# A change to a kernel

A Trainium2 kernel in raw Bass. Each change is traced through the code before it is run; then its result is given, and at the end why.

## The inputs

From the reference program:

~~~python
kernel_name = 'mk_conv_seq_d1_conv_nhwc512_r2_ec8667'
_drawn_inputs = setup_inputs
def setup_inputs(seed: int=0):
    np.random.seed(seed)
    _w = jnp.asarray
    def _rec_inputs():
        import jax
        import jax.numpy as jnp
        _gk = jax.random.key(seed)
        x = -0.000125 + 0.9999 * jax.random.normal(jax.random.fold_in(_gk, 1), (16, 32, 32, 256), jnp.float32)
        return x
    x = _rec_inputs()
    def _L0_conv_setup():
        import jax, jax.numpy as jnp
        import numpy as np
        C = 256
        def _maxpool2x2(x):
            B, H, W, Cc = x.shape
            return x.reshape(B, H // 2, 2, W // 2, 2, Cc).max(axis=(2, 4))
        key = jax.random.key(seed)
        ks = jax.random.split(key, 6)
        x = jax.random.normal(ks[0], (16, 32, 32, C), dtype=jnp.float32)
        s = lambda k, i, o: jax.random.normal(k, (i, o), dtype=jnp.float32) / np.sqrt(i)
        W_theta = s(ks[1], C, C // 8)
        W_phi = s(ks[2], C, C // 8)
        W_g = s(ks[3], C, C // 2)
        W_o = s(ks[4], C // 2, C)
        gamma = jnp.float32(0.7)
        return {'x': x, 'W_theta': W_theta, 'W_phi': W_phi, 'W_g': W_g, 'W_o': W_o, 'gamma': gamma}
    _L0_conv_all = _L0_conv_setup()
    _L0_conv_in = {k: v for k, v in _L0_conv_all.items() if k in ('W_theta', 'W_phi', 'W_g', 'W_o', 'gamma')}
    del _L0_conv_all
    return {'x': x, 'L0_conv_W_theta': _L0_conv_in['W_theta'], 'L0_conv_W_phi': _L0_conv_in['W_phi'], 'L0_conv_W_g': _L0_conv_in['W_g'], 'L0_conv_W_o': _L0_conv_in['W_o'], 'L0_conv_gamma': _L0_conv_in['gamma']}
def setup_inputs(seed=0):
    import zlib
    import numpy as np
    out = dict(_drawn_inputs(seed))
    spreads = {}
    factors = {}
    for name, (base, spread) in spreads.items():
        noise = np.random.default_rng([zlib.crc32(name.encode()), seed]).standard_normal(out[name].shape)
        drawn = base * np.exp(spread * noise) if base else spread * noise
        out[name] = jnp.asarray(drawn.astype(out[name].dtype))
    for name, factor in factors.items():
        out[name] = (out[name] * factor).astype(out[name].dtype)
    return out
~~~

## The kernel

This version passes the check below.

~~~python
import concourse.bass as bass
from concourse import mybir
from contextlib import ExitStack
B, H, W, C = 16, 32, 32, 256
P = 128
DK = C // 8
DV = C // 2
Q = H * W
NK = Q // 4
WIN = 4
TILES = Q // P
CC = C // P
KC = NK // P
HALF = Q // 2
HT = TILES // 2
THETA = 3 * DK
STACK = THETA + 2
GW = C + 2
PROJ = P + DV
WARM = 8
def nonlocal_block(nc, xt, xn, w_proj, w_out, out):
    f32, f32r = mybir.dt.float32, mybir.dt.float32r
    ALU = mybir.AluOpType
    ACT = mybir.ActivationFunctionType
    AX = mybir.AxisListType
    ctx = ExitStack()
    with ctx:
        def sb(name, shape, dt=f32):
            return ctx.enter_context(nc.sbuf_tensor(name, shape, dt))
        def bank(name):
            return ctx.enter_context(nc.psum_tensor(name, [P, HALF], f32))
        def sem(name):
            return ctx.enter_context(nc.semaphore(name))
        ident = sb("ident", [P, P])
        w_sb = sb("w_sb", [P, CC, PROJ])
        w_hi, w_lo = sb("w_hi", [P, CC, PROJ], f32r), sb("w_lo", [P, CC, PROJ], f32r)
        wo_sb, w_og = sb("wo_sb", [P, C + 1]), sb("w_og", [P, C])
        wo_hi, wo_lo = sb("wo_hi", [P, C], f32r), sb("wo_lo", [P, C], f32r)
        x_t = sb("x_t", [P, 2, 2, CC, HALF])
        x_hi, x_lo = sb("x_hi", [P, 2, 2, CC, HALF], f32r), sb("x_lo", [P, 2, 2, CC, HALF], f32r)
        x_n = sb("x_n", [P, 2, 2, HT, C])
        y_sb = sb("y_sb", [P, 2, HT, C])
        theta = sb("theta", [P, 3, Q], f32r)
        phi = sb("phi", [P, 3, NK], f32r)
        g_max = sb("g_max", [P, NK])
        g_hi, g_lo = sb("g_hi", [P, NK], f32r), sb("g_lo", [P, NK], f32r)
        G_hi, G_lo = sb("G_hi", [P, 3, KC, GW], f32r), sb("G_lo", [P, 3, KC, GW], f32r)
        neg_parts = sb("neg_parts", [P, P])
        neg_hi, neg_lo = sb("neg_hi", [TILES, P], f32r), sb("neg_lo", [TILES, P], f32r)
        e_sb = sb("e_sb", [P, 4, HALF])
        e_hi, e_lo = sb("e_hi", [P, 2, 4, HALF], f32r), sb("e_lo", [P, 2, 4, HALF], f32r)
        r_sum = sb("r_sum", [P, TILES])
        proj = [bank("proj0"), bank("proj1")]
        score = [bank("score0"), bank("score1")]
        shift = [bank("shift0"), bank("shift1")]
        outb = [bank("out0"), bank("out1")]
        neg_bank = score[1]
        phi_max = outb[1][THETA:P, 0:NK]
        LAST = B - 1
        def value_bank(i, h):
            return shift[h] if i < 2 else proj[h]
        def mix_bank(i):
            return outb[0] if i < 2 else proj[0] if i == LAST else score[0]
        def out_bank(i, t):
            if i >= LAST - 1:
                return (outb[0], outb[1], shift[0], shift[1])[t % 4]
            if i == LAST - 2:
                return (outb[0], outb[1], proj[0])[t % 3]
            return shift[t - 2] if t in (2, 3) else outb[t % 2]
        def shift_bank(i, n):
            if i == LAST:
                return (score[0], score[1], proj[1], score[0])[n]
            return shift[n % 2]
        w_in, wo_in, warm_ready = sem("w_in"), sem("wo_in"), sem("warm_ready")
        x0_in = sem("x0_in")
        xt_in = [[sem(f"xt_in{s}{h}") for h in range(2)] for s in range(2)]
        xn_in = [[sem(f"xn_in{s}{h}") for h in range(2)] for s in range(2)]
        neg_in = [sem(f"neg_in{s}") for s in range(3)]
        y_out = [sem(f"y_out{h}") for h in range(2)]
        fixed_ready, ident_zero, ident_ready = sem("fixed_ready"), sem("ident_zero"), sem("ident_ready")
        w_hi_ready, w_lo_ready = sem("w_hi_ready"), sem("w_lo_ready")
        wog_ready, wo_hi_ready, wo_lo_ready = sem("wog_ready"), sem("wo_hi_ready"), sem("wo_lo_ready")
        x0_hi_ready = [sem(f"x0_hi_ready{c}") for c in range(CC)]
        x0_lo_ready = sem("x0_lo_ready")
        x_hi_ready, x_lo_ready = sem("x_hi_ready"), sem("x_lo_ready")
        tp_ready, g_ready = sem("tp_ready"), sem("g_ready")
        theta_hi_ready, theta_lo_ready = sem("theta_hi_ready"), sem("theta_lo_ready")
        phi_pooled, phi_hi_ready, phi_lo_ready = sem("phi_pooled"), sem("phi_hi_ready"), sem("phi_lo_ready")
        g_pooled, g_hi_ready, g_lo_ready = sem("g_pooled"), sem("g_hi_ready"), sem("g_lo_ready")
        G_ready, G_hi_ready, G_lo_ready = sem("G_ready"), sem("G_hi_ready"), sem("G_lo_ready")
        score_ready, max_ready = sem("score_ready"), sem("max_ready")
        neg_hi_ready, neg_lo_ready = sem("neg_hi_ready"), sem("neg_lo_ready")
        neg_turned = sem("neg_turned")
        shifted_ready, e_ready, e_lo_ready = sem("shifted_ready"), sem("e_ready"), sem("e_lo_ready")
        out_ready, r_ready, y_ready = sem("out_ready"), sem("r_ready"), sem("y_ready")
        block = ctx.enter_context(nc.Block())
        def loads(i):
            return 16 * (i // 2 + 1)
        def loads_t(i, h):
            return loads(i) - 16 if i % 2 == 0 and h == 0 else loads(i)
        def neg_loads(i):
            return 32 * (i // 3 + 1)
        def max_row(i, r):
            return theta[THETA + r:THETA + r + 1, i % 3, :].bitcast(f32).rearrange("r (t n) -> r t n", t=TILES)
        def real(i):
            return 0 <= i < B
        @block.sync
        def _(sp):
            def load_t(i, h):
                if i >= 2:
                    sp.wait_ge(x_lo_ready, 2 * (i - 2) + h + 1)
                sp.dma_start(x_t[:, i % 2, h], xt[i, h]).then_inc(xt_in[i % 2][h], 16)
            def load_n(i, h):
                if i >= 2:
                    sp.wait_ge(y_ready, TILES * (i - 2) + HT * h + HT)
                sp.dma_start(x_n[:, i % 2, h], xn[i, h]).then_inc(xn_in[i % 2][h], 16)
            def max_into_stack(i):
                sp.wait_ge(neg_lo_ready, i + 1)
                sp.dma_start(max_row(i, 1), neg_lo[:, :].bitcast(f32)).then_inc(neg_in[i % 3], 16)
            def store(i, h):
                sp.wait_ge(y_ready, TILES * i + HT * h + HT)
                sp.dma_start(out[i, h], y_sb[:, h]).then_inc(y_out[h], 16)
            sp.dma_start(w_sb[:, :, :], w_proj).then_inc(w_in, 16)
            sp.dma_start(x_t[:, 0, 0], xt[0, 0]).then_inc(x0_in, 16)
            load_t(0, 1)
            sp.dma_start(wo_sb[:, :], w_out).then_inc(wo_in, 16)
            for i in (1, 2):
                for h in range(2):
                    load_t(i, h)
            for h in range(2):
                load_n(0, h)
            for h in range(2):
                load_t(3, h)
            max_into_stack(0)
            for s in range(2, LAST):
                a, b, d = s, s - 1, s - 2
                max_into_stack(b)
                for h in range(2):
                    if a + 2 < B:
                        load_t(a + 2, h)
                store(d, 0)
                for h in range(2):
                    load_n(b, h)
                store(d, 1)
            max_into_stack(LAST - 1)
            for h in range(2):
                load_n(LAST - 1, h)
            store(LAST - 2, 0)
            load_n(LAST, 0)
            max_into_stack(LAST)
            store(LAST - 2, 1)
            load_n(LAST, 1)
            store(LAST - 1, 0)
            store(LAST - 1, 1)
            store(LAST, 0)
            sp.wait_ge(y_ready, TILES * LAST + 6)
            sp.dma_start(out[LAST, 1, :, 0:2, :], y_sb[:, 1, 0:2, :]).then_inc(y_out[1], 16)
            sp.wait_ge(y_ready, TILES * LAST + 8)
            sp.dma_start(out[LAST, 1, :, 3:4, :], y_sb[:, 1, 3:4, :]).then_inc(y_out[1], 16)
            sp.wait_ge(y_out[0], 16 * B)
            sp.wait_ge(y_out[1], 16 * (B + 2))
        @block.tensor
        def _(pe):
            def first_project():
                for n, c in ((0, 0), (1, 0), (0, 1), (1, 1), (2, 1), (2, 0)):
                    if n == 0:
                        pe.wait_ge(x0_hi_ready[c], 1)
                        pe.wait_ge(w_hi_ready, 1)
                    elif n == 1:
                        pe.wait_ge(w_lo_ready, 1)
                    else:
                        pe.wait_ge(x0_lo_ready, 2 - c)
                    w, x = ((w_hi, x_hi), (w_lo, x_hi), (w_hi, x_lo))[n]
                    last = nc.tensor.matmul(proj[0][:, :], w[:, c, 0:P], x[:, 0, 0, c, :],
                                            start=(n == 0 and c == 0), stop=(n == 2 and c == 0))
                last.then_inc(tp_ready, 1)
            def project(i, h, cols, bank_, done):
                for c in range(CC):
                    for n, (w, x) in enumerate(((w_hi, x_hi), (w_lo, x_hi), (w_hi, x_lo))):
                        last = nc.tensor.matmul(bank_[:, :], w[:, c, cols:cols + P], x[:, i % 2, h, c, :],
                                                start=(c == 0 and n == 0), stop=(c == CC - 1 and n == 2))
                last.then_inc(done, 1)
            def theta_phi(i, h):
                if i in (1, 2):
                    pe.wait_ge(theta_lo_ready, 2 * (i - 1) + h + 1)
                    pe.wait_ge(phi_pooled, 2 * (i - 1) + h + 1)
                elif i > 2:
                    pe.wait_ge(g_pooled, 2 * (i - 1) + h + 1)
                if i == 0:
                    pe.wait_ge(x0_lo_ready, CC + 1)
                else:
                    pe.wait_ge(x_lo_ready, 2 * i + h + 1)
                project(i, h, 0, proj[h], tp_ready)
            def values(i, h):
                if i == 1:
                    pe.wait_ge(g_pooled, h + 1)
                elif i > 1:
                    pe.wait_ge(theta_lo_ready, 2 * i + h + 1)
                    pe.wait_ge(phi_pooled, 2 * i + h + 1)
                project(i, h, P, value_bank(i, h), g_ready)
            def scores(i, n):
                if n == 0:
                    pe.wait_ge(theta_lo_ready, 2 * i + 2)
                    pe.wait_ge(phi_lo_ready, i + 1)
                    if i == 1 or i == LAST:
                        pe.wait_ge(max_ready, 4 * (i - 1) + 3)
                    elif i > 1:
                        pe.wait_ge(G_lo_ready, i + 1)
                elif n == 1:
                    if i > 0:
                        pe.wait_ge(neg_lo_ready, i)
                else:
                    pe.wait_ge(max_ready, 4 * i + n - 1)
                for k in range(2):
                    t = 2 * n + k
                    last = nc.tensor.matmul(score[n % 2][:, NK * k:NK * (k + 1)],
                                            theta[0:THETA, i % 3, P * t:P * (t + 1)], phi[0:THETA, i % 3, :],
                                            start=(k == 0), stop=True, skip_group_check=True)
                last.then_inc(score_ready, 1)
            def turn_max(i):
                if i == 0:
                    pe.wait_ge(ident_ready, 1)
                    pe.wait_ge(fixed_ready, 4)
                pe.wait_ge(max_ready, 4 * i + 4)
                nc.tensor.transpose(neg_bank[:, 0:P], neg_parts[:, :], ident[:, :]).then_inc(neg_turned, 1)
            def mix(i):
                if i == 0:
                    pe.wait_ge(wo_lo_ready, 1)
                elif i == 1:
                    pe.wait_ge(G_lo_ready, 1)
                elif i == LAST:
                    pe.wait_ge(y_ready, TILES * (i - 2) + 6)
                else:
                    pe.wait_ge(max_ready, 4 * (i - 1) + 3)
                pe.wait_ge(g_hi_ready, i + 1)
                pe.wait_ge(g_lo_ready, i + 1)
                n = 0
                for k in range(KC):
                    cells = slice(P * k, P * (k + 1))
                    for g, w in ((g_hi, wo_hi), (g_hi, wo_lo), (g_lo, wo_hi)):
                        last = nc.tensor.matmul(mix_bank(i)[:, C * k:C * (k + 1)], g[:, cells], w[:, :],
                                                start=(n == 0), stop=(n % 3 == 2), skip_group_check=True)
                        n += 1
                last.then_inc(G_ready, 1)
            def shifted(i, n):
                h, k = divmod(n, KC)
                if n == 0:
                    pe.wait_ge(neg_in[i % 3], neg_loads(i))
                if i == LAST:
                    if n == 0:
                        pe.wait_ge(max_ready, 4 * i + 3)
                    elif n == 1:
                        pe.wait_ge(neg_lo_ready, i + 1)
                    elif n == 2:
                        pe.wait_ge(g_pooled, 2 * i + 2)
                    else:
                        pe.wait_ge(e_ready, 4 * i + 1)
                elif n >= 2:
                    pe.wait_ge(e_ready, 4 * i + n - 1)
                elif i == LAST - 1:
                    pe.wait_ge(e_ready, 4 * (i - 1) + n + 3)
                elif i > 0:
                    pe.wait_ge(y_ready, TILES * (i - 1) + 2 + n + 1)
                else:
                    pe.wait_ge(g_pooled, 2 + n + 1)
                nc.tensor.matmul(shift_bank(i, n)[:, :], phi[0:STACK, i % 3, P * k:P * (k + 1)],
                                 theta[0:STACK, i % 3, HALF * h:HALF * (h + 1)],
                                 start=True, stop=True).then_inc(shifted_ready, 1)
            def output(i, t):
                h, w = divmod(t, HT)
                if t == 0:
                    pe.wait_ge(G_lo_ready, max(i + 1, 2))
                if t == 1 and real(i + 2):
                    pe.wait_ge(phi_lo_ready, i + 3)
                if i == LAST:
                    pe.wait_ge(y_ready, TILES * i + t - 4 + 1)
                elif t < 2:
                    if i > 0:
                        pe.wait_ge(y_ready, TILES * (i - 1) + 6 + t + 1)
                elif i == LAST - 2 and t == 2:
                    pe.wait_ge(g_pooled, 2 * LAST + 1)
                elif i == LAST - 2:
                    pe.wait_ge(y_ready, TILES * i + t - 3 + 1)
                elif t < 4:
                    pe.wait_ge(e_ready, 4 * i + t + 1)
                elif i == LAST - 1:
                    pe.wait_ge(y_ready, TILES * i + t - 4 + 1)
                else:
                    pe.wait_ge(y_ready, TILES * i + (t - 4 if t < 6 else t - 2) + 1)
                cells = slice(P * w, P * (w + 1))
                n = 0
                for k in range(KC):
                    if w == 0:
                        pe.wait_ge(e_ready, 4 * i + KC * h + k + 1)
                    for e, G in ((e_hi, G_hi), (e_hi, G_lo), (e_lo, G_hi)):
                        if w == 0 and e is e_lo:
                            pe.wait_ge(e_lo_ready, 4 * i + KC * h + k + 1)
                        last = nc.tensor.matmul(out_bank(i, t)[:, 0:GW], e[:, i % 2, KC * h + k, cells], G[:, i % 3, k, :],
                                                start=(n == 0), stop=(n == 3 * KC - 1))
                        n += 1
                last.then_inc(out_ready, 1)
            def outputs(i, ts):
                for t in ts:
                    output(i, t)
            pe.wait_ge(warm_ready, 1)
            for n in range(WARM):
                nc.tensor.matmul(score[0][:, :], e_lo[:, 1, 3, 0:P], e_lo[:, 1, 3, :], start=True, stop=True)
            first_project()
            values(0, 0)
            theta_phi(0, 1)
            values(0, 1)
            theta_phi(1, 0)
            scores(0, 0)
            scores(0, 1)
            values(1, 0)
            scores(0, 2)
            scores(0, 3)
            theta_phi(1, 1)
            turn_max(0)
            values(1, 1)
            mix(0)
            theta_phi(2, 0)
            shifted(0, 0)
            scores(1, 0)
            shifted(0, 1)
            theta_phi(2, 1)
            mix(1)
            scores(1, 1)
            shifted(0, 2)
            values(2, 0)
            scores(1, 2)
            shifted(0, 3)
            values(2, 1)
            scores(1, 3)
            for s in range(2, B):
                a, b, d = s, s - 1, s - 2
                if s > 2:
                    for h in range(2):
                        theta_phi(a, h)
                        scores(b, h)
                        shifted(d, 2 + h)
                    for h in range(2):
                        values(a, h)
                        scores(b, 2 + h)
                if a < LAST:
                    outputs(d, (0, 1, 2))
                    turn_max(b)
                    outputs(d, (3, 4))
                    mix(a)
                    output(d, 5)
                    shifted(b, 0)
                    shifted(b, 1)
                    outputs(d, (6, 7))
            outputs(LAST - 2, (0, 1))
            turn_max(LAST - 1)
            scores(LAST, 0)
            outputs(LAST - 2, (2, 3))
            scores(LAST, 1)
            output(LAST - 2, 4)
            shifted(LAST - 1, 0)
            shifted(LAST - 1, 1)
            output(LAST - 2, 5)
            scores(LAST, 2)
            shifted(LAST - 1, 2)
            scores(LAST, 3)
            outputs(LAST - 2, (6, 7))
            shifted(LAST - 1, 3)
            turn_max(LAST)
            outputs(LAST - 1, (0, 1, 2, 3))
            shifted(LAST, 0)
            shifted(LAST, 1)
            shifted(LAST, 2)
            mix(LAST)
            output(LAST - 1, 4)
            shifted(LAST, 3)
            outputs(LAST - 1, (5, 6, 7))
            outputs(LAST, range(TILES))
        @block.scalar
        def _(act):
            def x_high(i, h):
                act.wait_ge(xt_in[i % 2][h], loads_t(i, h))
                if i >= 2:
                    act.wait_ge(g_ready, 2 * (i - 2) + h + 1)
                nc.scalar.copy(x_hi[:, i % 2, h], x_t[:, i % 2, h]).then_inc(x_hi_ready, 1)
            def first_x_high(c):
                act.wait_ge(x0_in, 16)
                nc.scalar.copy(x_hi[:, 0, 0, c, :], x_t[:, 0, 0, c, :]).then_inc(x0_hi_ready[c], 1)
            def theta_high(i, h):
                act.wait_ge(tp_ready, 2 * i + h + 1)
                nc.scalar.copy(theta[0:THETA, i % 3, HALF * h:HALF * (h + 1)],
                               proj[h][0:THETA, :]).then_inc(theta_hi_ready, 1)
            def phi_high(i):
                act.wait_ge(phi_pooled, 2 * i + 2)
                nc.scalar.copy(phi[0:DK, i % 3, :], phi_max)
                nc.scalar.copy(phi[DK:2 * DK, i % 3, :], phi_max).then_inc(phi_hi_ready, 1)
            def g_high(i):
                act.wait_ge(g_pooled, 2 * i + 2)
                if i > 0:
                    act.wait_ge(G_ready, i)
                nc.scalar.copy(g_hi[:, :], g_max[:, :]).then_inc(g_hi_ready, 1)
            def neg_high(i):
                act.wait_ge(neg_turned, i + 1)
                if i > 0:
                    act.wait_ge(neg_in[(i - 1) % 3], neg_loads(i - 1))
                nc.scalar.copy(neg_hi[:, :], neg_bank[0:TILES, 0:P]).then_inc(neg_hi_ready, 1)
                act.wait_ge(neg_hi_ready, i + 1)
                act.dma_start(max_row(i, 0), neg_hi[:, :].bitcast(f32)).then_inc(neg_in[i % 3], 16)
            def G_high(i):
                act.wait_ge(G_ready, i + 1)
                nc.scalar.copy(G_hi[:, i % 3, :, 0:C],
                               mix_bank(i)[:, :].rearrange("p (k c) -> p k c", k=KC)).then_inc(G_hi_ready, 1)
            def exps(i, n):
                h = n // KC
                act.wait_ge(shifted_ready, 4 * i + n + 1)
                if i >= 2:
                    act.wait_ge(out_ready, TILES * (i - 2) + HT * h + HT)
                nc.scalar.activation(e_hi[:, i % 2, n, :], shift_bank(i, n)[:, :], ACT.Exp)
                if i > 0:
                    act.wait_ge(e_lo_ready, 4 * (i - 1) + n + 1)
                nc.scalar.activation(e_sb[:, n, :], shift_bank(i, n)[:, :], ACT.Exp).then_inc(e_ready, 1)
            first_x_high(0)
            x_high(0, 1)
            theta_high(0, 0)
            x_high(1, 0)
            act.wait_ge(wog_ready, 1)
            nc.scalar.copy(wo_hi[:, :], w_og[:, :]).then_inc(wo_hi_ready, 1)
            x_high(1, 1)
            theta_high(0, 1)
            phi_high(0)
            x_high(2, 0)
            theta_high(1, 0)
            g_high(0)
            x_high(2, 1)
            theta_high(1, 1)
            neg_high(0)
            phi_high(1)
            G_high(0)
            g_high(1)
            theta_high(2, 0)
            exps(0, 0)
            exps(0, 1)
            theta_high(2, 1)
            G_high(1)
            phi_high(2)
            exps(0, 2)
            exps(0, 3)
            for s in range(2, B):
                a, b, d = s, s - 1, s - 2
                if s > 2:
                    for h in range(2):
                        theta_high(a, h)
                        exps(d, 2 + h)
                    phi_high(a)
                if a < LAST:
                    x_high(a + 1, 0)
                    x_high(a + 1, 1)
                if a < LAST:
                    g_high(a)
                neg_high(b)
                if a < LAST:
                    G_high(a)
                exps(b, 0)
                exps(b, 1)
            exps(LAST - 1, 2)
            neg_high(LAST)
            exps(LAST - 1, 3)
            g_high(LAST)
            exps(LAST, 0)
            exps(LAST, 1)
            G_high(LAST)
            exps(LAST, 2)
            exps(LAST, 3)
            act.wait_ge(y_ready, TILES * LAST + 7)
            act.dma_start(out[LAST, 1, :, 2:3, :], y_sb[:, 1, 2:3, :]).then_inc(y_out[1], 16)
        @block.gpsimd
        def _(pool):
            nc.gpsimd.memset(e_lo[:, 1, 3, :].bitcast(f32), 0.0).then_inc(warm_ready, 1)
            nc.gpsimd.memset(ident[:, :], 0.0).then_inc(ident_zero, 1)
            pool.wait_ge(ident_zero, 1)
            nc.gpsimd.affine_select(out=ident[:, :], in_=ident[:, :], compare_op=ALU.not_equal, fill=1.0,
                                    base=0, pattern=[[-1, P]], channel_multiplier=1).then_inc(ident_ready, 1)
            def x_low(i, h):
                pool.wait_ge(x_hi_ready, 2 * i + h)
                nc.gpsimd.tensor_tensor(x_lo[:, i % 2, h], x_t[:, i % 2, h], x_hi[:, i % 2, h].bitcast(f32),
                                        ALU.subtract).then_inc(x_lo_ready, 1)
            def e_low(i, n):
                pool.wait_ge(e_ready, 4 * i + n + 1)
                nc.gpsimd.tensor_tensor(e_lo[:, i % 2, n, :], e_sb[:, n, :], e_hi[:, i % 2, n, :].bitcast(f32),
                                        ALU.subtract).then_inc(e_lo_ready, 1)
            def g_low(i):
                pool.wait_ge(g_hi_ready, i + 1)
                nc.gpsimd.tensor_tensor(g_lo[:, :], g_max[:, :], g_hi[:, :].bitcast(f32),
                                        ALU.subtract).then_inc(g_lo_ready, 1)
            pool.wait_ge(wo_in, 16)
            nc.gpsimd.tensor_scalar(w_og[:, :], wo_sb[:, 0:C], wo_sb[:, C:C + 1], None, ALU.mult).then_inc(wog_ready, 1)
            pool.wait_ge(x0_lo_ready, CC + 1)
            nc.gpsimd.sem_inc(x_lo_ready, 2)
            x_low(1, 0)
            x_low(1, 1)
            pool.wait_ge(wo_hi_ready, 1)
            nc.gpsimd.tensor_tensor(wo_lo[:, :], w_og[:, :], wo_hi[:, :].bitcast(f32),
                                    ALU.subtract).then_inc(wo_lo_ready, 1)
            x_low(2, 0)
            g_low(0)
            x_low(2, 1)
            g_low(1)
            e_low(0, 0)
            e_low(0, 1)
            for s in range(2, B):
                a, b, d = s, s - 1, s - 2
                e_low(d, 2)
                e_low(d, 3)
                if a < LAST:
                    x_low(a + 1, 0)
                    g_low(a)
                    x_low(a + 1, 1)
                e_low(b, 0)
                e_low(b, 1)
            e_low(LAST - 1, 2)
            e_low(LAST - 1, 3)
            g_low(LAST)
            for n in range(4):
                e_low(LAST, n)
        @block.vector
        def _(dve):
            v = nc.vector
            def phi_pool(i, h):
                dve.wait_ge(tp_ready, 2 * i + h + 1)
                if h == 0 and i >= 3:
                    dve.wait_ge(y_ready, TILES * (i - 3) + TILES)
                elif h == 0 and i > 0:
                    dve.wait_ge(phi_lo_ready, i)
                v.tensor_reduce(phi_max[:, P * h:P * (h + 1)], proj[h][THETA:P, :].rearrange("p (w n) -> p n w", w=WIN),
                                AX.X, ALU.max).then_inc(phi_pooled, 1)
            def theta_low(i, h):
                rows, pixels = slice(DK, 2 * DK), slice(HALF * h, HALF * (h + 1))
                dve.wait_ge(theta_hi_ready, 2 * i + h + 1)
                v.tensor_tensor(theta[rows, i % 3, pixels], proj[h][rows, :], theta[rows, i % 3, pixels].bitcast(f32),
                                ALU.subtract).then_inc(theta_lo_ready, 1)
            def phi_low(i):
                dve.wait_ge(phi_hi_ready, i + 1)
                v.tensor_tensor(phi[2 * DK:THETA, i % 3, :], phi_max, phi[0:DK, i % 3, :].bitcast(f32),
                                ALU.subtract).then_inc(phi_lo_ready, 1)
            def g_pool(i, h):
                dve.wait_ge(g_ready, 2 * i + h + 1)
                if i > 0:
                    dve.wait_ge(g_lo_ready, i)
                v.tensor_reduce(g_max[:, P * h:P * (h + 1)], value_bank(i, h)[:, :].rearrange("p (w n) -> p n w", w=WIN),
                                AX.X, ALU.max).then_inc(g_pooled, 1)
            def maxima(i, n):
                dve.wait_ge(score_ready, 4 * i + n + 1)
                if n == 0 and i > 0:
                    dve.wait_ge(neg_turned, i)
                v.tensor_reduce(neg_parts[:, 2 * n:2 * n + 2], score[n % 2][:, :].rearrange("p (t k) -> p t k", t=2),
                                AX.X, ALU.max, negate=True).then_inc(max_ready, 1)
            def neg_low(i):
                dve.wait_ge(neg_hi_ready, i + 1)
                if i > 0:
                    dve.wait_ge(neg_in[(i - 1) % 3], neg_loads(i - 1))
                v.tensor_tensor(neg_lo[:, :], neg_bank[0:TILES, 0:P], neg_hi[:, :].bitcast(f32),
                                ALU.subtract).then_inc(neg_lo_ready, 1)
            def G_low(i):
                dve.wait_ge(G_hi_ready, i + 1)
                v.tensor_tensor(G_lo[:, i % 3, :, 0:C], mix_bank(i)[:, :].rearrange("p (k c) -> p k c", k=KC),
                                G_hi[:, i % 3, :, 0:C].bitcast(f32), ALU.subtract).then_inc(G_lo_ready, 1)
            def reciprocal(i, t):
                dve.wait_ge(out_ready, TILES * i + t + 1)
                v.reciprocal(r_sum[:, t:t + 1], out_bank(i, t)[:, C:C + 1]).then_inc(r_ready, 1)
            def finish(i, t):
                h, w = divmod(t, HT)
                if w == 0:
                    dve.wait_ge(xn_in[i % 2][h], loads(i))
                    if i > 0:
                        dve.wait_ge(y_out[h], 16 * i)
                dve.wait_ge(r_ready, TILES * i + t + 1)
                v.scalar_tensor_tensor(y_sb[:, h, w, :], out_bank(i, t)[:, 0:C], r_sum[:, t:t + 1],
                                       x_n[:, i % 2, h, w, :], ALU.mult, ALU.add).then_inc(y_ready, 1)
            v.memset(neg_parts[:, :], 0.0).then_inc(fixed_ready, 1)
            v.memset(phi[THETA:STACK, :, :].bitcast(f32), 1.0).then_inc(fixed_ready, 1)
            v.memset(G_hi[:, :, :, C:GW].bitcast(f32), 1.0).then_inc(fixed_ready, 1)
            v.memset(G_lo[:, :, :, C:GW].bitcast(f32), 0.0).then_inc(fixed_ready, 1)
            dve.wait_ge(w_in, 16)
            v.tensor_copy(w_hi[:, :, :], w_sb[:, :, :]).then_inc(w_hi_ready, 1)
            dve.wait_ge(w_hi_ready, 1)
            v.tensor_tensor(w_lo[:, :, :], w_sb[:, :, :], w_hi[:, :, :].bitcast(f32),
                            ALU.subtract).then_inc(w_lo_ready, 1)
            dve.wait_ge(x0_in, 16)
            v.tensor_copy(x_hi[:, 0, 0, 1, :], x_t[:, 0, 0, 1, :]).then_inc(x0_hi_ready[1], 1)
            for c in (1, 0):
                dve.wait_ge(x0_hi_ready[c], 1)
                v.tensor_tensor(x_lo[:, 0, 0, c, :], x_t[:, 0, 0, c, :], x_hi[:, 0, 0, c, :].bitcast(f32),
                                ALU.subtract).then_inc(x0_lo_ready, 1)
            def finishes(i, ts):
                for t in ts:
                    reciprocal(i, t)
                    finish(i, t)
            dve.wait_ge(x_hi_ready, 1)
            v.tensor_tensor(x_lo[:, 0, 1], x_t[:, 0, 1], x_hi[:, 0, 1].bitcast(f32),
                            ALU.subtract).then_inc(x0_lo_ready, 1)
            phi_pool(0, 0)
            theta_low(0, 0)
            phi_pool(0, 1)
            g_pool(0, 0)
            theta_low(0, 1)
            phi_low(0)
            g_pool(0, 1)
            phi_pool(1, 0)
            maxima(0, 0)
            maxima(0, 1)
            maxima(0, 2)
            maxima(0, 3)
            theta_low(1, 0)
            phi_pool(1, 1)
            neg_low(0)
            theta_low(1, 1)
            g_pool(1, 0)
            phi_low(1)
            g_pool(1, 1)
            G_low(0)
            phi_pool(2, 0)
            theta_low(2, 0)
            maxima(1, 0)
            phi_pool(2, 1)
            theta_low(2, 1)
            G_low(1)
            phi_low(2)
            maxima(1, 1)
            g_pool(2, 0)
            maxima(1, 2)
            g_pool(2, 1)
            maxima(1, 3)
            for s in range(2, B):
                a, b, d = s, s - 1, s - 2
                if s > 2:
                    for h in range(2):
                        phi_pool(a, h)
                        theta_low(a, h)
                        maxima(b, h)
                    phi_low(a)
                    g_pool(a, 0)
                    maxima(b, 2)
                    if a < LAST:
                        g_pool(a, 1)
                    maxima(b, 3)
                if a < LAST:
                    finishes(d, (0,))
                    neg_low(b)
                    finishes(d, (1, 2, 3, 4, 5))
                    G_low(a)
                    finishes(d, (6, 7))
            finishes(LAST - 2, (0,))
            neg_low(LAST - 1)
            finishes(LAST - 2, (1,))
            maxima(LAST, 0)
            finishes(LAST - 2, (2,))
            maxima(LAST, 1)
            finishes(LAST - 2, (3, 4))
            maxima(LAST, 2)
            finishes(LAST - 2, (5,))
            maxima(LAST, 3)
            finishes(LAST - 2, (6,))
            neg_low(LAST)
            finishes(LAST - 2, (7,))
            g_pool(LAST, 1)
            finishes(LAST - 1, (0, 1, 2, 3, 4))
            G_low(LAST)
            finishes(LAST - 1, (5, 6, 7))
            finishes(LAST, range(TILES))
_INS = ["x", "L0_conv_W_theta", "L0_conv_W_phi", "L0_conv_W_g", "L0_conv_W_o", "L0_conv_gamma"]
def kernel(**inputs):
    import numpy as _np
    import concourse.bacc as _bacc
    from concourse import mybir as _mybir
    from concourse.bass_utils import run_bass_kernel_spmd as _run
    nc = _bacc.Bacc("TRN2", target_bir_lowering=False, num_devices=1)
    x, w_t, w_p, w_g, w_o, gamma = (_np.asarray(inputs[name]) for name in _INS)
    cells = x.reshape(B, 2, 8, 2, 16, 2, C)
    laid = {
        "in_xt": cells.transpose(0, 1, 6, 3, 5, 4, 2).reshape(B, 2, CC, P, HALF).transpose(0, 1, 3, 2, 4),
        "in_xn": cells.transpose(0, 1, 4, 2, 3, 5, 6).reshape(B, 2, P, HT, C),
        "in_w_proj": _np.concatenate([w_t, w_t, w_t, w_p, w_g], axis=1).reshape(CC, P, PROJ).transpose(1, 0, 2),
        "in_w_out": _np.concatenate([w_o, _np.broadcast_to(_np.reshape(gamma, (1, 1)), (P, 1))], axis=1),
    }
    arrays, args = {}, []
    for name, a in laid.items():
        arrays[name] = _np.ascontiguousarray(a)
        args.append(nc.dram_tensor(name, a.shape, _mybir.dt.from_np(a.dtype), kind="ExternalInput").ap())
    out = nc.dram_tensor("out", (B, 2, P, HT, C), _mybir.dt.float32, kind="ExternalOutput").ap()
    nonlocal_block(nc, *args, out)
    r = _run(nc, [arrays], core_ids=[0])
    y = r.results[0]["out"].reshape(B, 2, 16, 8, 2, 2, C).transpose(0, 1, 3, 4, 2, 5, 6)
    return y.reshape(B, H, W, C)
~~~

## The check

Each version is built for the chip and then run in the instruction-level simulator with its race detector on. The run must end, and the outputs must be finite and agree with the reference within bounds. A version can fail by a data race, a semaphore race, a deadlock, NaN or inf, wrong values, a read of memory that it has not written, or a refusal by the build. The simulator fills memory that was never written with NaN and refuses most reads of bytes that still belong to an earlier tile. The race detector takes semaphore waits and drains, with what follows from them, as order. Queue order serves between TensorE's matmuls and transposes, except in the row-tile case below; on another engine it does not order a compute instruction's write after an earlier compute instruction's read, whatever the distance. It also counts as data races, when nothing orders them, two engines on one PSUM bank and 32-partition quadrant, reads included; two matmuls from different row tiles of one tiling mode into one bank and quadrant; and two Pool instructions in which different Q7 cores both read or both write the same 16 partitions, the cores being counted from each operand's start partition. A wait on an engine's compute instruction covers its earlier compute instructions. Most reads of SBUF or PSUM bytes last written under another tensor's name are refused, padding included.

## Change 1, to the kernel above

~~~diff
--- before.py
+++ after.py
@@ -62,10 +62,10 @@
         def mix_bank(i):
             return outb[0] if i < 2 else proj[0] if i == LAST else score[0]
         def out_bank(i, t):
-            if i >= LAST - 1:
-                return (outb[0], outb[1], shift[0], shift[1])[t % 4]
             if i == LAST - 2:
                 return (outb[0], outb[1], proj[0])[t % 3]
+            if i >= LAST - 1:
+                return proj[0] if i < LAST and t == 0 else (shift[1], outb[0], outb[1], shift[0])[t % 4]
             return shift[t - 2] if t in (2, 3) else outb[t % 2]
         def shift_bank(i, n):
             if i == LAST:
@@ -176,9 +176,16 @@
                 last.then_inc(tp_ready, 1)
             def project(i, h, cols, bank_, done):
                 for c in range(CC):
-                    for n, (w, x) in enumerate(((w_hi, x_hi), (w_lo, x_hi), (w_hi, x_lo))):
-                        last = nc.tensor.matmul(bank_[:, :], w[:, c, cols:cols + P], x[:, i % 2, h, c, :],
-                                                start=(c == 0 and n == 0), stop=(c == CC - 1 and n == 2))
+                    for n, w in enumerate((w_hi, w_lo)):
+                        nc.tensor.matmul(bank_[:, :], w[:, c, cols:cols + P], x_hi[:, i % 2, h, c, :],
+                                         start=(c == 0 and n == 0), stop=False)
+                for c in range(CC):
+                    if i == 0 and h == 1 and cols == 0:
+                        pe.wait_ge(x0_lo_ready, CC + 1 + c)
+                    elif i > 0 and cols == 0:
+                        pe.wait_ge(x_lo_ready, 2 * i + h + 1)
+                    last = nc.tensor.matmul(bank_[:, :], w_hi[:, c, cols:cols + P], x_lo[:, i % 2, h, c, :],
+                                            start=False, stop=(c == CC - 1))
                 last.then_inc(done, 1)
             def theta_phi(i, h):
                 if i in (1, 2):
@@ -186,10 +193,7 @@
                     pe.wait_ge(phi_pooled, 2 * (i - 1) + h + 1)
                 elif i > 2:
                     pe.wait_ge(g_pooled, 2 * (i - 1) + h + 1)
-                if i == 0:
-                    pe.wait_ge(x0_lo_ready, CC + 1)
-                else:
-                    pe.wait_ge(x_lo_ready, 2 * i + h + 1)
+                pe.wait_ge(x_hi_ready, 2 * i + h)
                 project(i, h, 0, proj[h], tp_ready)
             def values(i, h):
                 if i == 1:
@@ -201,6 +205,7 @@
             def scores(i, n):
                 if n == 0:
                     pe.wait_ge(theta_lo_ready, 2 * i + 2)
+                    pe.wait_ge(phi_hi_ready, 2 * i + 2)
                     pe.wait_ge(phi_lo_ready, i + 1)
                     if i == 1 or i == LAST:
                         pe.wait_ge(max_ready, 4 * (i - 1) + 3)
@@ -229,7 +234,7 @@
                 elif i == 1:
                     pe.wait_ge(G_lo_ready, 1)
                 elif i == LAST:
-                    pe.wait_ge(y_ready, TILES * (i - 2) + 6)
+                    pe.wait_ge(y_ready, TILES * (i - 1) + 1)
                 else:
                     pe.wait_ge(max_ready, 4 * (i - 1) + 3)
                 pe.wait_ge(g_hi_ready, i + 1)
@@ -271,9 +276,14 @@
                 if t == 0:
                     pe.wait_ge(G_lo_ready, max(i + 1, 2))
                 if t == 1 and real(i + 2):
+                    pe.wait_ge(phi_hi_ready, 2 * (i + 2) + 2)
                     pe.wait_ge(phi_lo_ready, i + 3)
-                if i == LAST:
+                if i == LAST or (i == LAST - 1 and t > 4):
                     pe.wait_ge(y_ready, TILES * i + t - 4 + 1)
+                elif i == LAST - 1 and t < 3:
+                    pe.wait_ge(y_ready, TILES * (i - 1) + 5 + t + 1)
+                elif i == LAST - 1:
+                    pe.wait_ge(e_ready, 4 * i + t)
                 elif t < 2:
                     if i > 0:
                         pe.wait_ge(y_ready, TILES * (i - 1) + 6 + t + 1)
@@ -283,8 +293,6 @@
                     pe.wait_ge(y_ready, TILES * i + t - 3 + 1)
                 elif t < 4:
                     pe.wait_ge(e_ready, 4 * i + t + 1)
-                elif i == LAST - 1:
-                    pe.wait_ge(y_ready, TILES * i + t - 4 + 1)
                 else:
                     pe.wait_ge(y_ready, TILES * i + (t - 4 if t < 6 else t - 2) + 1)
                 cells = slice(P * w, P * (w + 1))
@@ -320,12 +328,12 @@
             values(1, 1)
             mix(0)
             theta_phi(2, 0)
+            scores(1, 0)
+            theta_phi(2, 1)
             shifted(0, 0)
-            scores(1, 0)
             shifted(0, 1)
-            theta_phi(2, 1)
+            scores(1, 1)
             mix(1)
-            scores(1, 1)
             shifted(0, 2)
             values(2, 0)
             scores(1, 2)
@@ -361,8 +369,8 @@
             shifted(LAST - 1, 1)
             output(LAST - 2, 5)
             scores(LAST, 2)
+            scores(LAST, 3)
             shifted(LAST - 1, 2)
-            scores(LAST, 3)
             outputs(LAST - 2, (6, 7))
             shifted(LAST - 1, 3)
             turn_max(LAST)
@@ -391,7 +399,7 @@
                                proj[h][0:THETA, :]).then_inc(theta_hi_ready, 1)
             def phi_high(i):
                 act.wait_ge(phi_pooled, 2 * i + 2)
-                nc.scalar.copy(phi[0:DK, i % 3, :], phi_max)
+                nc.scalar.copy(phi[0:DK, i % 3, :], phi_max).then_inc(phi_hi_ready, 1)
                 nc.scalar.copy(phi[DK:2 * DK, i % 3, :], phi_max).then_inc(phi_hi_ready, 1)
             def g_high(i):
                 act.wait_ge(g_pooled, 2 * i + 2)
@@ -422,15 +430,15 @@
             x_high(0, 1)
             theta_high(0, 0)
             x_high(1, 0)
+            theta_high(0, 1)
+            x_high(1, 1)
+            phi_high(0)
+            theta_high(1, 0)
             act.wait_ge(wog_ready, 1)
             nc.scalar.copy(wo_hi[:, :], w_og[:, :]).then_inc(wo_hi_ready, 1)
-            x_high(1, 1)
-            theta_high(0, 1)
-            phi_high(0)
             x_high(2, 0)
-            theta_high(1, 0)
+            x_high(2, 1)
             g_high(0)
-            x_high(2, 1)
             theta_high(1, 1)
             neg_high(0)
             phi_high(1)
@@ -451,10 +459,13 @@
                         theta_high(a, h)
                         exps(d, 2 + h)
                     phi_high(a)
-                if a < LAST:
+                if a == 2:
+                    x_high(a + 1, 0)
+                    g_high(a)
+                    x_high(a + 1, 1)
+                elif a < LAST:
                     x_high(a + 1, 0)
                     x_high(a + 1, 1)
-                if a < LAST:
                     g_high(a)
                 neg_high(b)
                 if a < LAST:
@@ -493,15 +504,15 @@
                                         ALU.subtract).then_inc(g_lo_ready, 1)
             pool.wait_ge(wo_in, 16)
             nc.gpsimd.tensor_scalar(w_og[:, :], wo_sb[:, 0:C], wo_sb[:, C:C + 1], None, ALU.mult).then_inc(wog_ready, 1)
-            pool.wait_ge(x0_lo_ready, CC + 1)
+            pool.wait_ge(x0_lo_ready, 2 * CC)
             nc.gpsimd.sem_inc(x_lo_ready, 2)
             x_low(1, 0)
             x_low(1, 1)
             pool.wait_ge(wo_hi_ready, 1)
             nc.gpsimd.tensor_tensor(wo_lo[:, :], w_og[:, :], wo_hi[:, :].bitcast(f32),
                                     ALU.subtract).then_inc(wo_lo_ready, 1)
+            g_low(0)
             x_low(2, 0)
-            g_low(0)
             x_low(2, 1)
             g_low(1)
             e_low(0, 0)
@@ -510,7 +521,11 @@
                 a, b, d = s, s - 1, s - 2
                 e_low(d, 2)
                 e_low(d, 3)
-                if a < LAST:
+                if a == 2:
+                    g_low(a)
+                    x_low(a + 1, 0)
+                    x_low(a + 1, 1)
+                elif a < LAST:
                     x_low(a + 1, 0)
                     g_low(a)
                     x_low(a + 1, 1)
@@ -529,6 +544,7 @@
                 if h == 0 and i >= 3:
                     dve.wait_ge(y_ready, TILES * (i - 3) + TILES)
                 elif h == 0 and i > 0:
+                    dve.wait_ge(phi_hi_ready, 2 * i)
                     dve.wait_ge(phi_lo_ready, i)
                 v.tensor_reduce(phi_max[:, P * h:P * (h + 1)], proj[h][THETA:P, :].rearrange("p (w n) -> p n w", w=WIN),
                                 AX.X, ALU.max).then_inc(phi_pooled, 1)
@@ -538,7 +554,7 @@
                 v.tensor_tensor(theta[rows, i % 3, pixels], proj[h][rows, :], theta[rows, i % 3, pixels].bitcast(f32),
                                 ALU.subtract).then_inc(theta_lo_ready, 1)
             def phi_low(i):
-                dve.wait_ge(phi_hi_ready, i + 1)
+                dve.wait_ge(phi_hi_ready, 2 * i + 1)
                 v.tensor_tensor(phi[2 * DK:THETA, i % 3, :], phi_max, phi[0:DK, i % 3, :].bitcast(f32),
                                 ALU.subtract).then_inc(phi_lo_ready, 1)
             def g_pool(i, h):
@@ -595,26 +611,27 @@
                     reciprocal(i, t)
                     finish(i, t)
             dve.wait_ge(x_hi_ready, 1)
-            v.tensor_tensor(x_lo[:, 0, 1], x_t[:, 0, 1], x_hi[:, 0, 1].bitcast(f32),
-                            ALU.subtract).then_inc(x0_lo_ready, 1)
+            for c in range(CC):
+                v.tensor_tensor(x_lo[:, 0, 1, c, :], x_t[:, 0, 1, c, :], x_hi[:, 0, 1, c, :].bitcast(f32),
+                                ALU.subtract).then_inc(x0_lo_ready, 1)
             phi_pool(0, 0)
             theta_low(0, 0)
             phi_pool(0, 1)
-            g_pool(0, 0)
             theta_low(0, 1)
             phi_low(0)
-            g_pool(0, 1)
-            phi_pool(1, 0)
+            g_pool(0, 0)
             maxima(0, 0)
             maxima(0, 1)
+            g_pool(0, 1)
             maxima(0, 2)
             maxima(0, 3)
+            phi_pool(1, 0)
             theta_low(1, 0)
+            neg_low(0)
             phi_pool(1, 1)
-            neg_low(0)
             theta_low(1, 1)
+            phi_low(1)
             g_pool(1, 0)
-            phi_low(1)
             g_pool(1, 1)
             G_low(0)
             phi_pool(2, 0)
@@ -622,9 +639,9 @@
             maxima(1, 0)
             phi_pool(2, 1)
             theta_low(2, 1)
+            maxima(1, 1)
             G_low(1)
             phi_low(2)
-            maxima(1, 1)
             g_pool(2, 0)
             maxima(1, 2)
             g_pool(2, 1)
@@ -656,11 +673,9 @@
             maxima(LAST, 1)
             finishes(LAST - 2, (3, 4))
             maxima(LAST, 2)
-            finishes(LAST - 2, (5,))
             maxima(LAST, 3)
-            finishes(LAST - 2, (6,))
+            finishes(LAST - 2, (5, 6, 7))
             neg_low(LAST)
-            finishes(LAST - 2, (7,))
             g_pool(LAST, 1)
             finishes(LAST - 1, (0, 1, 2, 3, 4))
             G_low(LAST)
~~~

### Trace

1. Hunks in order.
- `out_bank`: image 14 tile 0 goes to `proj[0]`; the other tiles of 14 and 15 rotate `shift[1], outb[0], outb[1], shift[0]`.
- `project`: the `x_hi` matmuls come first, then the `x_lo` matmuls behind new waits.
- `theta_phi`: waits `x_hi_ready >= 2i+h`.
- `scores`: adds `phi_hi_ready >= 2i+2`.
- `mix(LAST)`: waits `y_ready >= 113`.
- `output`: adds a `phi_hi_ready` wait at t=1; new waits for image 14.
- PE prologue and tail reordered.
- `phi_high`: both copies increment `phi_hi_ready`.
- ACT prologue and trip a=2 reordered.
- Pool waits `x0_lo_ready >= 4`; `g_low` moved.
- `phi_pool` adds `phi_hi_ready >= 2i`; `phi_low` waits `2i+1`.
- DVE splits `x_lo[:, 0, 1]` by c; prologue and tail reordered.

2. `project`. `x_hi_ready` counts (0,1)=1, (1,0)=2, (1,1)=3, so `2i+h` names the right copy. `x0_lo_ready` now reaches 4. `theta_phi(0,1)` waits 3 for c=0 and 4 for c=1, and Pool waits 4. `values` has `cols == P` and no wait, but follows `theta_phi` of the same half on PE. Only the first matmul has `start=True`. Were the weights covered? `first_project` waited `w_hi_ready` and `w_lo_ready` earlier. Closed.

3. `phi_high` against `phi_low`. Both read `phi_max = outb[1][THETA:P, 0:NK]`, which is bank `out1`, partitions 96 to 127, columns 0 to 255.
- ACT: `copy(phi[0:DK, i % 3, :], phi_max).then_inc(phi_hi_ready, 1)`, then `copy(phi[DK:2 * DK, i % 3, :], phi_max).then_inc(phi_hi_ready, 1)`.
- DVE: `dve.wait_ge(phi_hi_ready, 2 * i + 1)`, then `tensor_tensor(phi[2 * DK:THETA, ...], phi_max, phi[0:DK, ...])`.

For i=0 the first copy brings the count to 1 and the second to 2, and DVE waits for 1. For i=7 the counts are 15 and 16, and the wait is 15. For i=15 they are 31 and 32, and the wait is 31. The old wait `i + 1` was met only by the second copy, which covered both.

Does another DVE wait order `phi_low(0)` after the second copy? DVE's earlier waits are `x_hi_ready` 1, `tp_ready` 1 and 2, and `theta_hi_ready` 1 and 2. `theta_high(0, 1)` is the latest ACT instruction among them, and it precedes `phi_high(0)` on ACT. `tp_ready` 2 comes from `theta_phi(0,1)`, which waits on nothing from `phi_high`.

Does the second copy wait for DVE instead? Its only wait is `phi_pooled >= 2`, which comes from `phi_pool(0,1)`, ahead of `phi_low(0)`. So ACT's second read and DVE's read of bank `out1`, quadrant 3, are unordered. The Trainium skill, PSUM — Partial Sum Buffer, states that two engines on one bank and quadrant collide even when both only read, and that colliding reads return wrong data. The check counts this as a data race, and it arises at image 0.

4. Is that point reached? ACT's order is `first_x_high(0)`, `x_high(0,1)`, `theta_high(0,0)`, `x_high(1,0)`, `theta_high(0,1)`, `x_high(1,1)`, `phi_high(0)`.
- `theta_high(0,0)` needs `first_project`, which needs DVE's first two `x0_lo_ready` increments, issued before any dependent wait.
- `theta_high(0,1)` needs `theta_phi(0,1)`: `x_hi_ready` 1 and `x0_lo_ready` 3 and 4, which DVE issues before `phi_pool(0,0)`.
- The loads `load_t(1, h)` have no waits.
- `phi_pool(0,1)` follows `theta_low(0,0)`, which needs only `theta_hi_ready` 1.

No cycle stands before `phi_low(0)`. No earlier bank conflict either: `phi_pool` reads quadrant 3 of `proj[h]` while ACT reads quadrants 0 to 2, and `theta_low` waits for `theta_high`.

5. Other users of `phi_hi_ready`. `scores(i,0)` waits `2i+2` before reading `phi[0:THETA]`. `phi_pool(i,0)` waits `2i`, so the previous image's copies finish before `phi_max` is rewritten. `output(i,1)` waits `2(i+2)+2` before writing `outb[1]`. All three name the second copy and close.

6. The rest of the prologue, checked for deadlock.
- `theta_phi(1,0)` waits `theta_lo_ready` 1, `phi_pooled` 1, `x_hi_ready` 2 and `x_lo_ready` 3; Pool's `x_low(1,0)` needs `wo_in`, `x0_lo_ready` 4 and `x_hi_ready` 2.
- `values(1,0)` waits `g_pooled` 1, and `g_pool(0,0)` precedes `maxima(0,0)`.
- `theta_phi(1,1)` needs `x_lo_ready` 4, which Pool issues ahead of its `wo_hi_ready` wait.
- `neg_low(0)` needs `neg_high(0)`, which follows `theta_high(1,1)` and `turn_max(0)`; `maxima(0,3)` is done by then.
- `mix(0)` needs `g_low(0)`, after `g_high(0)`, after `x_high(2,1)`, whose load waits `x_lo_ready` 2.
- `theta_phi(2,0)` needs `x_low(2,0)`, which follows `g_low(0)` and is free by then.
- `scores(1,1)` writes `score[1]` behind `neg_lo_ready` 1.
- `mix(1)` waits `G_lo_ready` 1 and `g_lo_ready` 2; `g_low(1)` follows `x_low(2,1)`.
- DVE's `maxima(1,1)` now precedes `G_low(1)`, matching `scores(1,1)` before `mix(1)` on PE.

Each wait has a producer that can run.

7. Trip a=2. ACT issues `x_high(3,0)`, `g_high(2)`, `x_high(3,1)`. `g_high(2)` needs `g_pooled` 6 and `G_ready` 2, both from the prologue. Pool's `g_low(2)` then precedes `x_low(3,0)`, whose first consumer is `theta_phi(3,0)` in trip 3. No cycle forms here.

8. Tail banks. Image 13 uses `outb0, outb1, proj0, outb0, outb1, proj0, outb0, outb1`, and its tile t brings `y_ready` to 105+t.
- Image 14, t=0: `proj[0]`, last read by tile (13,5), wait 110.
- t=1: `outb[0]`, tile (13,6), wait 111.
- t=2: `outb[1]`, tile (13,7), wait 112.
- t=3: `shift[0]`, read by `exps(14,2)`, wait `e_ready` 59.
- t=4: `shift[1]`, read by `exps(14,3)`. The wait `e_ready >= 4i+t` is 60, which names it.
- t=5, 6, 7: waits 114, 115, 116 name tiles 1, 2, 3, the same banks.
- Image 15, t=0: `shift[1]`, last read by tile (14,4), wait 117; later tiles follow the period of four.
- `mix(15)` writes `proj[0]` after wait 113, the finish of tile (14,0).

Every bank is released by the count named.

9. Tail order. DVE's `maxima(15,3)` needs `scores(15,3)`, which PE issues before `shifted(14,2)`, waiting `max_ready` 62 from `maxima(15,1)`. `output(13,6)` waits `y_ready` 108 from tile (13,3), finished earlier. `neg_low(15)` follows `finishes(13, (5,6,7))`, whose outputs precede `turn_max(15)` on PE. This drains without a cycle.

10. Weighing. The operands keep their engines and memories and, apart from DVE's split of `x_lo[:, 0, 1]` by c, their shapes, and no space grows, so the build should accept the kernel. The counts and bank hand-overs of steps 2 and 5 to 9 close, and no deadlock precedes image 0's `phi_low`. Step 3 leaves ACT's second `phi_max` copy unordered against DVE's read of the same bank and quadrant, on every schedule and for every image. The forecast is a failure by a PSUM bank conflict, reported as a data race at image 0.

Verdict before the run: it fails with a data race (chance of passing: 4 in 100).

### Result

The version failed with a data race.

~~~text
PsumBankConflict: PSUM bank conflict (core 0): DVE READ(out1) and the earlier Activation READ(out1) both use PSUM bank 7, partitions 96-127, and nothing orders them: the earlier instruction is Activation instruction #8 and engine DVE is only synchronized with Activation instructions through #7.
Prior Instruction I-2504 : ACT TensorCopy out=[dt.float32r@phi_set+24576:[[768, 32], [1, 256]]] in=[dt.float32@out1_set+49152:[[512, 32], [1, 256]]]  update:S[phi_hi_ready]++1
Current Instruction I-3426 : DVE TensorTensor wait:S[phi_hi_ready]>=1 out=[dt.float32r@phi_set+49152:[[768, 32], [1, 256]]] in=[dt.float32@out1_set+49152:[[512, 32], [1, 256]], dt.float32@phi_set:[[768, 32], [1, 256]]] op=AluOpType.subtract  update:S[phi_lo_ready]++1
~~~

## Trying a fix

Step 3 found this: Activation instruction #8, phi_high(0)'s second copy, and phi_low(0), waiting on phi_hi_ready>=1, both read bank 7, partitions 96-127. The repair must make DVE wait for the second increment, count 2 * i + 2. The other waits already name it.

~~~diff
--- before.py
+++ after.py
@@ -555,5 +555,5 @@
                                 ALU.subtract).then_inc(theta_lo_ready, 1)
             def phi_low(i):
-                dve.wait_ge(phi_hi_ready, 2 * i + 1)
+                dve.wait_ge(phi_hi_ready, 2 * i + 2)
                 v.tensor_tensor(phi[2 * DK:THETA, i % 3, :], phi_max, phi[0:DK, i % 3, :].bitcast(f32),
                                 ALU.subtract).then_inc(phi_lo_ready, 1)
~~~

Count `2 * i + 2` names the second copy of image i, which is issued behind `phi_pooled` alone and never waits for `phi_low(i)`, so the two reads of `out1` are ordered and no cycle arises. The same point was awaited before the change. The remaining risk is a fault hidden behind image 0 in the reordered prologue or in the tail's new bank rotation; recounting the waits there finds each bank released by its named count. Chance of passing: 91 in 100.

The patched version passed the check.

The run confirms that waiting for the second increment orders the two reads; the patched version was not run on a chip. It cures the fault but gives up `phi_low`'s overlap with the second copy and leaves the first copy's increment without a waiter of its own. "The repair must make DVE wait" is too strong: `act.wait_ge(phi_lo_ready, i + 1)` ahead of the second copy would order them too, untested.

## Why change 1 failed

The deciding rule is in the check's text and in the Trainium skill, PSUM — Partial Sum Buffer: two engines on one bank and quadrant collide even when both only read. In the first kernel only the second copy incremented, so the wait `i + 1` covered both reads.

A chip would be harmed too where the reads overlap: the page reports status 1004 and wrong read data. Overlap is likely, since the first copy's end releases DVE's read and the second copy follows the first on ACT with no wait between them; not run.

The trace in hindsight. Step 3 decided it: at image 0 the run stopped on the pair that the step names.

One statement of step 5 is too wide: `phi_pool(i,0)` waits `phi_hi_ready >= 2 * i` only for images 1 and 2. From image 3 it waits `y_ready >= TILES * (i - 3) + TILES`, and `output(i - 3, 1)`, which lies behind that count, has itself waited for `phi_hi_ready` `2 * i`, so step 5's finding holds.

Step 2 is too wide as well where it says that `values` follows `theta_phi` of the same half: no `theta_phi(0, 0)` is issued, and `values(0, 0)` follows `first_project`, which has waited for both `x0_hi_ready` and for `x0_lo_ready` 2, so its operands are covered.

Step 3's list of DVE's earlier waits leaves out `w_in`, `w_hi_ready`, `x0_in` and `x0_hi_ready`; none comes from `phi_high`, so the finding holds. The result confirms step 4: the point is reached with no earlier fault. The patched version differs only in `phi_low`'s wait and passed, which supports steps 2 and 5 to 9 in the simulator, not on the chip. The trace named no second fault.

To carry over. When a change lowers a consumer's wait to an earlier instruction of the producing engine, list what that engine still does after the named instruction. Where the consumer is on another engine, any remaining access to the same PSUM bank and quadrant, a read included, must be ordered against it. In SBUF the same holds for overlapping bytes of which at least one side is a write.
